# A change to a kernel

A Trainium2 kernel in Tile for eight cores. Each change is traced through the code before it is run; then its result is given, and at the end why.

## The inputs

From the reference program:

~~~python
kernel_name = 'mk_adj_preln_d2_adj_r2_54a78e'
~~~

The reference program's inputs, by name, type and shape, before any split over the cores:

~~~text
x: bfloat16 [8, 1024, 256]
adj: bfloat16 [8, 1024, 1024]
L0_gnn_W: bfloat16 [256, 512]
L1_gnn_W1: bfloat16 [512, 256]
L1_gnn_b1: bfloat16 [512]
L1_gnn_gamma: bfloat16 [512]
L1_gnn_beta: bfloat16 [512]
L1_gnn_W2: bfloat16 [256, 512]
L1_gnn_b2: bfloat16 [256]
~~~

## The kernel

This version passes the check below.

~~~python
from contextlib import ExitStack
from concourse import mybir, bass
from concourse.masks import make_identity
from concourse.libnrt import ArmIdentity
from concourse.kernels.custom_comms.operand import get_peer_info
ACT = mybir.ActivationFunctionType
ALU = mybir.AluOpType
dt = mybir.dt
BF, F32 = dt.bfloat16, dt.float32
ET = mybir.EngineType
NT, J4 = 8, 4
TINY = 1.1754944e-38
EPS = 1e-5
def input_shard_spec():
    b = ("core_a", "core_b", "hbm")
    return {"x": (b, None, None), "adj": (b, None, None)}
def _to_rank0(arm):
    base = arm.logical - arm.logical % 8
    for k in range(128):
        a = ArmIdentity(k, n=128)
        if a.logical == base:
            return get_peer_info(arm.pa, a.pa)
    raise AssertionError("rank 0 not found")
def kernel(tc, ins, outs):
    nc = tc.nc
    v, sc, gp, te = nc.vector, nc.scalar, nc.gpsimd, nc.tensor
    out = outs[0]
    x_d, adj_d = ins["x"], ins["adj"]
    with ExitStack() as es:
        sb = es.enter_context(tc.sbuf_pool(name="sb", bufs=1))
        sm = es.enter_context(tc.sbuf_pool(name="sm", bufs=4))
        sj = es.enter_context(tc.sbuf_pool(name="sj", bufs=1))
        psA = es.enter_context(tc.psum_pool(name="psA", bufs=4))
        psG = es.enter_context(tc.psum_pool(name="psG", bufs=1))
        def T(shape, d, name):
            return sb.tile([128] + list(shape), d, name=name)
        warm = T([2], F32, "warm")
        v.memset(warm[:], 1.0)
        eps_t = T([1], F32, "eps_t")
        v.memset(eps_t[:], EPS)
        sc.activation(warm[:, 1:2], warm[:, 0:1], ACT.Sqrt)
        ident = T([128], F32, "ident")
        make_identity(nc, ident[:])
        x_sb = [T([2, 256], BF, f"xin{J}") for J in range(4)]
        xv = x_d[0].rearrange("(J p b) f -> J p b f", p=128, b=2)
        for J in range(4):
            nc.sync.dma_start(out=x_sb[J][:], in_=xv[J])
        W0 = T([2, 512], BF, "W0")
        nc.sync.dma_start(out=W0[:], in_=ins["L0_gnn_W"].rearrange("(ob p) k -> p ob k", p=128))
        adj = [T([2, 1024], BF, f"adj{J}") for J in range(4)]
        av = adj_d[0].rearrange("(J p b) e -> J p b e", p=128, b=2)
        for J in range(4):
            nc.sync.dma_start(out=adj[J][:], in_=av[J])
        W1 = T([2, 2, 256], BF, "W1")
        nc.sync.dma_start(out=W1[:], in_=ins["L1_gnn_W1"].rearrange("(hb p b) o -> p hb b o", p=128, b=2))
        W2 = T([2, 512], BF, "W2")
        nc.sync.dma_start(out=W2[:], in_=ins["L1_gnn_W2"].rearrange("(ob p) k -> p ob k", p=128))
        b1b = T([2, 2], BF, "b1b")
        gam = T([512], BF, "gam")
        bet = T([512], BF, "bet")
        b2b = T([256], BF, "b2b")
        gp.dma_start(out=gam[:], in_=ins["L1_gnn_gamma"][:].partition_broadcast(128))
        gp.dma_start(out=bet[:], in_=ins["L1_gnn_beta"][:].partition_broadcast(128))
        gp.dma_start(out=b2b[:], in_=ins["L1_gnn_b2"][:].partition_broadcast(128))
        gp.dma_start(out=b1b[:], in_=ins["L1_gnn_b1"].rearrange("(hb p b) -> p hb b", p=128, b=2))
        b1f = T([4], F32, "b1f")
        gp.tensor_copy(b1f[:], b1b[:].rearrange("p a b -> p (a b)"))
        ones = T([1], BF, "ones")
        gp.memset(ones[:], 1.0)
        def ptile():
            return psA.tile([128, 512], F32, name="w")
        def transpose_pairs(dst_ps, src_bf):
            te.transpose(dst_ps, src_bf.bitcast(F32), ident[:])
        def xt(t):
            return x_sb[t // 2][:, t % 2, :]
        mv1 = T([NT, 2], F32, "mv1")
        rs1 = T([NT], F32, "rs1")
        nm1 = T([NT], F32, "nm1")
        h1 = T([NT, 256], BF, "h1")
        hT = T([NT, 128, 2], BF, "hT")
        def ln_stats(src, mv):
            st = sm.tile([128, 6], F32, name="st")
            v.bn_stats(st[:], src)
            v.bn_aggr(mv, st[:])
        def ln_finish(mv, rs, nm, n):
            sd = sm.tile([128, n], F32, name="sd")
            sc.activation(sd[:], mv[:, :, 1], ACT.Sqrt, bias=eps_t[:, 0:1])
            v.reciprocal(rs, sd[:])
            v.scalar_tensor_tensor(nm, mv[:, :, 0], -1.0, rs, op0=ALU.mult, op1=ALU.mult)
        for J in range(4):
            for b in range(2):
                t = 2 * J + b
                ln_stats(xt(t), mv1[:, t, :])
            s = slice(2 * J, 2 * J + 2)
            ln_finish(mv1[:, s, :], rs1[:, s], nm1[:, s], 2)
            for b in range(2):
                t = 2 * J + b
                sc.activation(h1[:, t, :], xt(t), ACT.Relu, bias=nm1[:, t:t + 1], scale=rs1[:, t:t + 1])
        WT = T([2, 256, 2], BF, "WT")
        pw = ptile()
        for kb in range(2):
            for ob in range(2):
                transpose_pairs(pw[:, (kb * 2 + ob) * 128:(kb * 2 + ob + 1) * 128], W0[:, ob, kb * 256:(kb + 1) * 256])
        v.tensor_copy(WT[:].rearrange("p k o b -> p (k o b)").bitcast(F32), pw[:])
        z = T([NT, 257], BF, "z")
        gp.memset(z[:, :, 256:257], 1.0)
        u = T([NT, 256], F32, "u")
        for g4 in range(2):
            ph = ptile()
            for k in range(4):
                transpose_pairs(ph[:, k * 128:(k + 1) * 128], h1[:, g4 * 4 + k, :])
            v.tensor_copy(hT[:, g4 * 4:g4 * 4 + 4].rearrange("p t n b -> p (t n b)").bitcast(F32), ph[:])
        for t in range(NT):
            puz = ptile()
            for b in range(2):
                te.matmul(puz[:], lhsT=hT[:, t, :, b], rhs=WT[:, :, :, b].rearrange("p k o -> p (k o)"),
                          start=b == 0, stop=b == 1)
            sc.copy(u[:, t, :], puz[:, 0:256])
            v.tensor_copy(z[:, t, 0:256], puz[:, 256:512])
        adjT = [T([4, 128, 2], BF, f"adjT{t}") for t in range(NT)]
        H = [T([4, 128, 2], BF, f"H{t}") for t in range(NT)]
        HT = [T([4, 128, 2], BF, f"HT{t}") for t in range(NT)]
        for t in range(NT):
            pa = ptile()
            for Jp in range(4):
                transpose_pairs(pa[:, Jp * 128:(Jp + 1) * 128], adj[t // 2][:, t % 2, Jp * 256:(Jp + 1) * 256])
            dst = adjT[t][:].rearrange("p j i b -> p (j i b)").bitcast(F32)
            if t % 2:
                v.tensor_copy(dst, pa[:])
            else:
                sc.copy(dst, pa[:])
            v.tensor_scalar(H[t][:].rearrange("p j i b -> p (j i b)"), adj[t // 2][:, t % 2, :], 0.0, None,
                            op0=ALU.not_equal)
        x1 = T([NT, 256], F32, "x1")
        base = u
        h2 = T([NT, 256], BF, "h2")
        mv2 = T([NT, 2], F32, "mv2")
        rs2 = T([NT], F32, "rs2")
        nm2 = T([NT], F32, "nm2")
        rdeg = T([NT], F32, "rdeg")
        cnt = psA.tile([128, 512], F32, name="w")
        G = [psG.tile([128, 2, 256], F32, name=f"g{k}") for k in range(4)]
        def acc_mm(Gs, e, rhs, c, first, last):
            te.matmul(Gs[e // 2][:, e % 2, :], lhsT=H[c][:, e // 2, :, e % 2], rhs=rhs,
                      start=first and e % 2 == 0, stop=last, skip_group_check=True)
        for t in range(NT):
            pg = ptile()
            for tp in range(NT):
                te.matmul(pg[:, 0:257], lhsT=adjT[t][:, tp // 2, :, tp % 2], rhs=z[:, tp, :],
                          start=tp == 0, stop=tp == NT - 1)
            v.tensor_scalar(rdeg[:, t:t + 1], pg[:, 256:257], 1e-6, None, op0=ALU.max)
            v.reciprocal(rdeg[:, t:t + 1], rdeg[:, t:t + 1])
            tmp = sm.tile([128, 256], F32, name="tmp")
            v.scalar_tensor_tensor(tmp[:], pg[:, 0:256], rdeg[:, t:t + 1], u[:, t, :], op0=ALU.mult, op1=ALU.add)
            v.scalar_tensor_tensor(x1[:, t, :], tmp[:], 0.0, xt(t), op0=ALU.max, op1=ALU.add)
            ln_stats(x1[:, t, :], mv2[:, t, :])
            ln_finish(mv2[:, t:t + 1, :], rs2[:, t:t + 1], nm2[:, t:t + 1], 1)
            sc.activation(h2[:, t, :], x1[:, t, :], ACT.Relu, bias=nm2[:, t:t + 1], scale=rs2[:, t:t + 1])
            gp.tensor_tensor(base[:, t, :], x1[:, t, :], b2b[:], op=ALU.add)
            gp.tensor_tensor(base[:, t, :], base[:, t, :], h2[:, t, :], op=ALU.add)
        CG = 4
        for c in range(CG):
            for e in range(NT):
                acc_mm(G, e, h2[:, c, :], c, c == 0, False)
        for e in range(NT):
            for c in range(CG, NT):
                acc_mm(G, e, h2[:, c, :], c, False, c == NT - 1)
        for e in range(NT):
            for c in range(NT):
                te.matmul(cnt[:, e:e + 1], lhsT=H[c][:, e // 2, :, e % 2], rhs=ones[:],
                          start=c == 0 and e == 0, stop=c == NT - 1, skip_group_check=True)
        Be = T([NT], F32, "Be")
        v.tensor_scalar(Be[:], cnt[:, 0:NT], 1.0, None, op0=ALU.max)
        v.reciprocal(Be[:], Be[:])
        for t in range(NT):
            v.tensor_scalar(HT[t][:].rearrange("p j i b -> p (j i b)"),
                            adjT[t][:].rearrange("p j i b -> p (j i b)"), 0.0, None, op0=ALU.not_equal)
        m = T([NT, 257], BF, "m")
        gp.tensor_copy(m[:, :, 256:257].rearrange("p (j b) o -> p j (b o)", b=2), adjT[0][:, :, 0, :])
        def evac_edges(Gs, dst, w):
            for e in range(NT):
                if e % 2:
                    v.tensor_scalar(dst[:, e, 0:256], Gs[e // 2][:, e % 2, :], Be[:, e:e + 1], None, op0=ALU.mult)
                else:
                    sc.activation(dst[:, e, 0:256], Gs[e // 2][:, e % 2, :], ACT.Copy, scale=Be[:, e:e + 1])
        evac_edges(G, m, 257)
        W1T = T([4, 128, 2], BF, "W1T")
        pw1 = ptile()
        for hb in range(2):
            for b in range(2):
                k = hb * 2 + b
                transpose_pairs(pw1[:, k * 128:(k + 1) * 128], W1[:, hb, b, :])
        v.tensor_copy(W1T[:].rearrange("p k i b -> p (k i b)").bitcast(F32), pw1[:])
        gW = T([2, 512], F32, "gW")
        gWc = T([2, 512], BF, "gWc")
        S = T([2], F32, "S")
        tcol = T([2], F32, "tcol")
        for ob in range(2):
            junk = sj.tile([128, 512], F32, name="tmp2")
            v.scalar_tensor_tensor(gW[:, ob, :], W2[:, ob, :], 1.0, gam[:], op0=ALU.mult, op1=ALU.mult,
                                   accum_out=S[:, ob:ob + 1])
            v.scalar_tensor_tensor(junk[:], W2[:, ob, :], 1.0, bet[:], op0=ALU.mult, op1=ALU.mult,
                                   accum_out=tcol[:, ob:ob + 1])
        v.tensor_scalar(S[:], S[:], 1.0 / 512, None, op0=ALU.mult)
        for ob in range(2):
            v.tensor_scalar(gWc[:, ob, :], gW[:, ob, :], S[:, ob:ob + 1], None, op0=ALU.subtract)
        W2T = T([2, 257, 2], BF, "W2T")
        gp.memset(W2T[:, :, 256, :], 1.0 / 512)
        pw2 = ptile()
        for hb in range(2):
            for ob in range(2):
                k = hb * 2 + ob
                transpose_pairs(pw2[:, k * 128:(k + 1) * 128], gWc[:, ob, hb * 256:(hb + 1) * 256])
        v.tensor_copy(W2T[:, :, 0:256, :].rearrange("p h o b -> p h (o b)").bitcast(F32),
                      pw2[:].rearrange("p (h o) -> p h o", h=2))
        t_bc = T([256], F32, "t_bc")
        pt = ptile()
        for ob in range(2):
            te.matmul(pt[:, ob * 128:(ob + 1) * 128], lhsT=tcol[:, ob:ob + 1].to_broadcast([128, 128]), rhs=ident[:],
                      start=ob == 0, stop=ob == 1, skip_group_check=True)
        v.tensor_copy(t_bc[:], pt[:, 0:256])
        Dn = T([NT], F32, "Dn")
        q = h1
        qT = hT
        r = T([4, 1024], BF, "r")
        r2 = T([4, 1024], BF, "r2")
        for t in range(NT):
            pq = ptile()
            for e in range(NT):
                te.matmul(pq[:, 0:257], lhsT=HT[t][:, e // 2, :, e % 2], rhs=m[:, e, :],
                          start=e == 0, stop=e == NT - 1)
            pos = sm.tile([128, 1], F32, name="pos")
            rec = sm.tile([128, 1], F32, name="rec")
            v.tensor_scalar(rec[:], pq[:, 256:257], TINY, None, op0=ALU.max)
            v.tensor_scalar(pos[:], pq[:, 256:257], 0.0, None, op0=ALU.is_gt)
            v.reciprocal(rec[:], rec[:])
            v.tensor_tensor(Dn[:, t:t + 1], rec[:], pos[:], op=ALU.mult)
            sc.activation(q[:, t, :], pq[:, 0:256], ACT.Copy, scale=Dn[:, t:t + 1])
        for g4 in range(2):
            pT = ptile()
            for k in range(4):
                transpose_pairs(pT[:, k * 128:(k + 1) * 128], q[:, g4 * 4 + k, :])
            v.tensor_copy(qT[:, g4 * 4:g4 * 4 + 4].rearrange("p t n b -> p (t n b)").bitcast(F32), pT[:])
            cs = slice(g4 * 512, g4 * 512 + 512)
            for k in range(4):
                py = ptile()
                for b in range(2):
                    te.matmul(py[:], lhsT=W1T[:, k, :, b],
                              rhs=qT[:, g4 * 4:g4 * 4 + 4, :, b].rearrange("p t n -> p (t n)"),
                              start=b == 0, stop=b == 1)
                sc.activation(r[:, k, cs], py[:], ACT.Relu, bias=b1f[:, k:k + 1])
                v.tensor_tensor(r2[:, k, cs], r[:, k, cs], r[:, k, cs], op=ALU.mult)
        xw2 = T([NT, 256], BF, "xw2")
        for t in range(NT):
            px = ptile()
            ts = slice(t * 128, t * 128 + 128)
            for k in range(4):
                te.matmul(px[:, 0:257], lhsT=r[:, k, ts], rhs=W2T[:, k // 2, :, k % 2], start=k == 0, stop=k == 3,
                          skip_group_check=True)
            for k in range(4):
                te.matmul(px[:, 257:258], lhsT=r2[:, k, ts], rhs=ones[:], start=False, stop=k == 3,
                          skip_group_check=True)
            mean = sm.tile([128, 4], F32, name="mean")
            v.tensor_copy(mean[:, 0:2], px[:, 256:258])
            v.tensor_tensor(mean[:, 2:3], mean[:, 0:1], mean[:, 0:1], op=ALU.mult)
            v.scalar_tensor_tensor(mean[:, 3:4], mean[:, 1:2], 1.0 / 512, mean[:, 2:3], op0=ALU.mult,
                                   op1=ALU.subtract)
            v.tensor_scalar(mean[:, 3:4], mean[:, 3:4], 0.0, None, op0=ALU.max)
            sd = sm.tile([128, 1], F32, name="sd3")
            sc.activation(sd[:], mean[:, 3:4], ACT.Sqrt, bias=eps_t[:, 0:1])
            v.reciprocal(sd[:], sd[:])
            v.scalar_tensor_tensor(xw2[:, t, :], px[:, 0:256], sd[:], t_bc[:], op0=ALU.mult, op1=ALU.add)
        G2 = [psG.tile([128, 2, 256], F32, name=f"g{k}") for k in range(4)]
        for c in range(CG):
            for e in range(NT):
                acc_mm(G2, e, xw2[:, c, :], c, c == 0, False)
        for e in range(NT):
            for c in range(CG, NT):
                acc_mm(G2, e, xw2[:, c, :], c, False, c == NT - 1)
        m2 = T([NT, 256], BF, "m2")
        evac_edges(G2, m2, 256)
        o_sb = [T([2, 256], BF, f"o{J}") for J in range(4)]
        recv = [T([8, 2, 256], BF, f"recv{J}") for J in range(4)]
        for t in range(NT):
            po = ptile()
            for e in range(NT):
                te.matmul(po[:, 0:256], lhsT=HT[t][:, e // 2, :, e % 2], rhs=m2[:, e, :],
                          start=e == 0, stop=e == NT - 1)
            v.scalar_tensor_tensor(o_sb[t // 2][:, t % 2, :], po[:, 0:256], Dn[:, t:t + 1], base[:, t, :],
                                   op0=ALU.mult, op1=ALU.add)
        ov = out.rearrange("r (J p b) f -> J p r b f", p=128, b=2)
        with tc.collective(replica_groups=[list(range(8))], shared_outs=[a[:] for a in recv], sems=4) as cc:
            for arm in tc.SwitchCoreId([ET.Pool], n=128):
                rank = arm.logical % 8
                if rank:
                    peer = _to_rank0(arm)
                    for J in range(4):
                        cc.remote_dma(recv[J][:, rank], o_sb[J][:], remote_sem=cc.sems[J],
                                      pid=peer.peer_pid, routing_id=peer.peer_routing_id,
                                      dma_engine_mask=peer.peer_dma_mask)
                else:
                    cc.wait_entry_barrier(synchronizes=[recv[0][:]])
                    total = 0
                    for k in range(128):
                        a = ArmIdentity(k, n=128)
                        if a.logical // 8 == arm.logical // 8 and a.logical != arm.logical:
                            total += bin(get_peer_info(a.pa, arm.pa).peer_dma_mask).count("1")
                    for J in range(4):
                        cc.wait_inc(cc.sems[J], total, acquire=[recv[J][:]])
            pid = nc.sync.partition_id()
            with tc.If(pid == 0):
                for J in range(4):
                    nc.sync.dma_start(out=ov[J][:, 0], in_=o_sb[J][:])
                    nc.sync.dma_start(out=ov[J][:, 1:8], in_=recv[J][:, 1:8])
~~~

## The check

Each version is built for the chip and then run in the instruction-level simulator with its race detector on. The run must end, and the outputs must be finite and agree with the reference within bounds. A version can fail by a data race, a semaphore race, a deadlock, NaN or inf, wrong values, a read of memory that it has not written, or a refusal by the build. The simulator fills memory that was never written with NaN and refuses most reads of bytes that still belong to an earlier tile. Tile gives a tile its slot at its first write; tiles of one tag take their slots in the order in which the code first writes them, while other ready work may be reordered; a deadlock over slots is found when the kernel is built.

## Change 1, to the kernel above

~~~diff
--- before.py
+++ after.py
@@ -23,61 +23,75 @@
     raise AssertionError("rank 0 not found")
 def kernel(tc, ins, outs):
     nc = tc.nc
+    with tc.manual_schedule(engines={ET.PE}):
+        _compute(tc, nc, ins, outs)
+def _compute(tc, nc, ins, outs):
     v, sc, gp, te = nc.vector, nc.scalar, nc.gpsimd, nc.tensor
     out = outs[0]
-    x_d, adj_d = ins["x"], ins["adj"]
     with ExitStack() as es:
         sb = es.enter_context(tc.sbuf_pool(name="sb", bufs=1))
         sm = es.enter_context(tc.sbuf_pool(name="sm", bufs=4))
-        sj = es.enter_context(tc.sbuf_pool(name="sj", bufs=1))
         psA = es.enter_context(tc.psum_pool(name="psA", bufs=4))
         psG = es.enter_context(tc.psum_pool(name="psG", bufs=1))
         def T(shape, d, name):
             return sb.tile([128] + list(shape), d, name=name)
-        warm = T([2], F32, "warm")
-        v.memset(warm[:], 1.0)
+        def ptile():
+            return psA.tile([128, 512], F32, name="w")
+        def gtile(k):
+            return psG.tile([128, 2, 256], F32, name=f"g{k}")
+        wrm = T([256], BF, "wrm")
+        v.memset(wrm[:], 1.0)
         eps_t = T([1], F32, "eps_t")
         v.memset(eps_t[:], EPS)
-        sc.activation(warm[:, 1:2], warm[:, 0:1], ACT.Sqrt)
+        act_w = T([1], F32, "act_w")
+        sc.activation(act_w[:], eps_t[:], ACT.Sqrt)
         ident = T([128], F32, "ident")
         make_identity(nc, ident[:])
         x_sb = [T([2, 256], BF, f"xin{J}") for J in range(4)]
-        xv = x_d[0].rearrange("(J p b) f -> J p b f", p=128, b=2)
+        xv = ins["x"][0].rearrange("(J p b) f -> J p b f", p=128, b=2)
         for J in range(4):
             nc.sync.dma_start(out=x_sb[J][:], in_=xv[J])
         W0 = T([2, 512], BF, "W0")
         nc.sync.dma_start(out=W0[:], in_=ins["L0_gnn_W"].rearrange("(ob p) k -> p ob k", p=128))
         adj = [T([2, 1024], BF, f"adj{J}") for J in range(4)]
-        av = adj_d[0].rearrange("(J p b) e -> J p b e", p=128, b=2)
+        av = ins["adj"][0].rearrange("(J p b) e -> J p b e", p=128, b=2)
         for J in range(4):
             nc.sync.dma_start(out=adj[J][:], in_=av[J])
         W1 = T([2, 2, 256], BF, "W1")
         nc.sync.dma_start(out=W1[:], in_=ins["L1_gnn_W1"].rearrange("(hb p b) o -> p hb b o", p=128, b=2))
         W2 = T([2, 512], BF, "W2")
         nc.sync.dma_start(out=W2[:], in_=ins["L1_gnn_W2"].rearrange("(ob p) k -> p ob k", p=128))
-        b1b = T([2, 2], BF, "b1b")
-        gam = T([512], BF, "gam")
-        bet = T([512], BF, "bet")
         b2b = T([256], BF, "b2b")
-        gp.dma_start(out=gam[:], in_=ins["L1_gnn_gamma"][:].partition_broadcast(128))
-        gp.dma_start(out=bet[:], in_=ins["L1_gnn_beta"][:].partition_broadcast(128))
-        gp.dma_start(out=b2b[:], in_=ins["L1_gnn_b2"][:].partition_broadcast(128))
-        gp.dma_start(out=b1b[:], in_=ins["L1_gnn_b1"].rearrange("(hb p b) -> p hb b", p=128, b=2))
-        b1f = T([4], F32, "b1f")
-        gp.tensor_copy(b1f[:], b1b[:].rearrange("p a b -> p (a b)"))
+        nc.sync.dma_start(out=b2b[:], in_=ins["L1_gnn_b2"][:].partition_broadcast(128))
+        par = T([3, 2, 2], BF, "par")
+        for k, nm in enumerate(("L1_gnn_b1", "L1_gnn_gamma", "L1_gnn_beta")):
+            nc.sync.dma_start(out=par[:, k], in_=ins[nm].rearrange("(hb p b) -> p hb b", p=128, b=2))
+        parf = T([3, 4], F32, "parf")
+        gp.tensor_copy(parf[:].rearrange("p k h -> p (k h)"), par[:].rearrange("p k h b -> p (k h b)"))
+        gmS = T([4], BF, "gmS")
+        gp.tensor_scalar(gmS[:], parf[:, 1, :], 1.0 / 512, None, op0=ALU.mult)
         ones = T([1], BF, "ones")
         gp.memset(ones[:], 1.0)
-        def ptile():
-            return psA.tile([128, 512], F32, name="w")
-        def transpose_pairs(dst_ps, src_bf):
+        pwarm = ptile()
+        for k in range(14):
+            te.matmul(pwarm[:, 0:256], lhsT=wrm[:, 0:128], rhs=wrm[:], start=True, stop=True)
+        def tr(dst_ps, src_bf):
             te.transpose(dst_ps, src_bf.bitcast(F32), ident[:])
         def xt(t):
             return x_sb[t // 2][:, t % 2, :]
+        def adjrow(t):
+            return adj[t // 2][:, t % 2, :]
         mv1 = T([NT, 2], F32, "mv1")
         rs1 = T([NT], F32, "rs1")
         nm1 = T([NT], F32, "nm1")
         h1 = T([NT, 256], BF, "h1")
         hT = T([NT, 128, 2], BF, "hT")
+        WT = T([2, 256, 2], BF, "WT")
+        uz = T([NT, 513], BF, "uz")
+        gp.memset(uz[:, :, 512:513], 1.0)
+        adjT = [T([4, 128, 2], BF, f"adjT{t}") for t in range(NT)]
+        H = [T([4, 128, 2], BF, f"H{t}") for t in range(NT)]
+        HT = T([NT, 4, 128, 2], BF, "HT")
         def ln_stats(src, mv):
             st = sm.tile([128, 6], F32, name="st")
             v.bn_stats(st[:], src)
@@ -87,160 +101,187 @@
             sc.activation(sd[:], mv[:, :, 1], ACT.Sqrt, bias=eps_t[:, 0:1])
             v.reciprocal(rs, sd[:])
             v.scalar_tensor_tensor(nm, mv[:, :, 0], -1.0, rs, op0=ALU.mult, op1=ALU.mult)
-        for J in range(4):
-            for b in range(2):
-                t = 2 * J + b
+        def ln1(J):
+            for t in (2 * J, 2 * J + 1):
                 ln_stats(xt(t), mv1[:, t, :])
             s = slice(2 * J, 2 * J + 2)
             ln_finish(mv1[:, s, :], rs1[:, s], nm1[:, s], 2)
+            for t in (2 * J, 2 * J + 1):
+                sc.activation(h1[:, t, :], xt(t), ACT.Relu, bias=nm1[:, t:t + 1], scale=rs1[:, t:t + 1])
+        def h1T(J):
+            ph = ptile()
+            for k in range(2):
+                tr(ph[:, k * 128:(k + 1) * 128], h1[:, J * 2 + k, :])
+            v.tensor_copy(hT[:, J * 2:J * 2 + 2].rearrange("p t n b -> p (t n b)").bitcast(F32), ph[:, 0:256])
+        def uzmm(t):
+            pu = ptile()
             for b in range(2):
-                t = 2 * J + b
-                sc.activation(h1[:, t, :], xt(t), ACT.Relu, bias=nm1[:, t:t + 1], scale=rs1[:, t:t + 1])
-        WT = T([2, 256, 2], BF, "WT")
+                te.matmul(pu[:], lhsT=hT[:, t, :, b], rhs=WT[:, :, :, b].rearrange("p k o -> p (k o)"),
+                          start=b == 0, stop=b == 1)
+            if t % 3 == 2:
+                v.tensor_copy(uz[:, t, 0:512], pu[:])
+            else:
+                sc.copy(uz[:, t, 0:512], pu[:])
+        def adj_T(t):
+            pa = gtile(t % 4)[:].rearrange("p a b -> p (a b)")
+            for Jp in range(4):
+                tr(pa[:, Jp * 128:(Jp + 1) * 128], adjrow(t)[:, Jp * 256:(Jp + 1) * 256])
+            dst = adjT[t][:].rearrange("p j i b -> p (j i b)").bitcast(F32)
+            if t % 2:
+                v.tensor_copy(dst, pa)
+            else:
+                sc.copy(dst, pa)
+        def mkH(t):
+            v.tensor_scalar(H[t][:].rearrange("p j i b -> p (j i b)"), adjrow(t), 0.0, None, op0=ALU.not_equal)
+        def mkHT(t):
+            v.tensor_scalar(HT[:, t].rearrange("p j i b -> p (j i b)"),
+                            adjT[t][:].rearrange("p j i b -> p (j i b)"), 0.0, None, op0=ALU.not_equal)
+        for J in range(4):
+            ln1(J)
         pw = ptile()
         for kb in range(2):
             for ob in range(2):
-                transpose_pairs(pw[:, (kb * 2 + ob) * 128:(kb * 2 + ob + 1) * 128], W0[:, ob, kb * 256:(kb + 1) * 256])
-        v.tensor_copy(WT[:].rearrange("p k o b -> p (k o b)").bitcast(F32), pw[:])
-        z = T([NT, 257], BF, "z")
-        gp.memset(z[:, :, 256:257], 1.0)
-        u = T([NT, 256], F32, "u")
-        for g4 in range(2):
-            ph = ptile()
-            for k in range(4):
-                transpose_pairs(ph[:, k * 128:(k + 1) * 128], h1[:, g4 * 4 + k, :])
-            v.tensor_copy(hT[:, g4 * 4:g4 * 4 + 4].rearrange("p t n b -> p (t n b)").bitcast(F32), ph[:])
-        for t in range(NT):
-            puz = ptile()
-            for b in range(2):
-                te.matmul(puz[:], lhsT=hT[:, t, :, b], rhs=WT[:, :, :, b].rearrange("p k o -> p (k o)"),
-                          start=b == 0, stop=b == 1)
-            sc.copy(u[:, t, :], puz[:, 0:256])
-            v.tensor_copy(z[:, t, 0:256], puz[:, 256:512])
-        adjT = [T([4, 128, 2], BF, f"adjT{t}") for t in range(NT)]
-        H = [T([4, 128, 2], BF, f"H{t}") for t in range(NT)]
-        HT = [T([4, 128, 2], BF, f"HT{t}") for t in range(NT)]
-        for t in range(NT):
-            pa = ptile()
-            for Jp in range(4):
-                transpose_pairs(pa[:, Jp * 128:(Jp + 1) * 128], adj[t // 2][:, t % 2, Jp * 256:(Jp + 1) * 256])
-            dst = adjT[t][:].rearrange("p j i b -> p (j i b)").bitcast(F32)
-            if t % 2:
-                v.tensor_copy(dst, pa[:])
-            else:
-                sc.copy(dst, pa[:])
-            v.tensor_scalar(H[t][:].rearrange("p j i b -> p (j i b)"), adj[t // 2][:, t % 2, :], 0.0, None,
-                            op0=ALU.not_equal)
+                k = kb * 2 + ob
+                tr(pw[:, k * 128:(k + 1) * 128], W0[:, ob, kb * 256:(kb + 1) * 256])
+        sc.copy(WT[:].rearrange("p k o b -> p (k o b)").bitcast(F32), pw[:])
+        h1T(0)
+        h1T(1)
+        for t in range(4):
+            uzmm(t)
+        h1T(2)
+        adj_T(0)
+        h1T(3)
+        adj_T(1)
+        for t in range(4, 8):
+            uzmm(t)
+        adj_T(2)
+        adj_T(3)
         x1 = T([NT, 256], F32, "x1")
-        base = u
+        base = T([NT, 256], F32, "base")
         h2 = T([NT, 256], BF, "h2")
         mv2 = T([NT, 2], F32, "mv2")
         rs2 = T([NT], F32, "rs2")
         nm2 = T([NT], F32, "nm2")
-        rdeg = T([NT], F32, "rdeg")
-        cnt = psA.tile([128, 512], F32, name="w")
-        G = [psG.tile([128, 2, 256], F32, name=f"g{k}") for k in range(4)]
-        def acc_mm(Gs, e, rhs, c, first, last):
-            te.matmul(Gs[e // 2][:, e % 2, :], lhsT=H[c][:, e // 2, :, e % 2], rhs=rhs,
-                      start=first and e % 2 == 0, stop=last, skip_group_check=True)
-        for t in range(NT):
+        deg = T([NT], F32, "deg")
+        def agg(t):
             pg = ptile()
             for tp in range(NT):
-                te.matmul(pg[:, 0:257], lhsT=adjT[t][:, tp // 2, :, tp % 2], rhs=z[:, tp, :],
+                te.matmul(pg[:, 0:257], lhsT=adjT[t][:, tp // 2, :, tp % 2], rhs=uz[:, tp, 256:513],
                           start=tp == 0, stop=tp == NT - 1)
-            v.tensor_scalar(rdeg[:, t:t + 1], pg[:, 256:257], 1e-6, None, op0=ALU.max)
-            v.reciprocal(rdeg[:, t:t + 1], rdeg[:, t:t + 1])
+            v.tensor_scalar(deg[:, t:t + 1], pg[:, 256:257], 1e-6, None, op0=ALU.max)
+            v.reciprocal(deg[:, t:t + 1], deg[:, t:t + 1])
             tmp = sm.tile([128, 256], F32, name="tmp")
-            v.scalar_tensor_tensor(tmp[:], pg[:, 0:256], rdeg[:, t:t + 1], u[:, t, :], op0=ALU.mult, op1=ALU.add)
+            v.scalar_tensor_tensor(tmp[:], pg[:, 0:256], deg[:, t:t + 1], uz[:, t, 0:256], op0=ALU.mult,
+                                   op1=ALU.add)
             v.scalar_tensor_tensor(x1[:, t, :], tmp[:], 0.0, xt(t), op0=ALU.max, op1=ALU.add)
             ln_stats(x1[:, t, :], mv2[:, t, :])
             ln_finish(mv2[:, t:t + 1, :], rs2[:, t:t + 1], nm2[:, t:t + 1], 1)
             sc.activation(h2[:, t, :], x1[:, t, :], ACT.Relu, bias=nm2[:, t:t + 1], scale=rs2[:, t:t + 1])
             gp.tensor_tensor(base[:, t, :], x1[:, t, :], b2b[:], op=ALU.add)
             gp.tensor_tensor(base[:, t, :], base[:, t, :], h2[:, t, :], op=ALU.add)
-        CG = 4
-        for c in range(CG):
+        def acc_mm(Gs, e, rhs, c, first, last):
+            te.matmul(Gs[e // 2][:, e % 2, :], lhsT=H[c][:, e // 2, :, e % 2], rhs=rhs,
+                      start=first and e % 2 == 0, stop=last, skip_group_check=True)
+        def gc(Gs, src, c):
             for e in range(NT):
-                acc_mm(G, e, h2[:, c, :], c, c == 0, False)
+                acc_mm(Gs, e, src[:, c, :], c, c == 0, False)
+        def ge(Gs, src, cs, after=None):
+            for e in range(NT):
+                for c in cs:
+                    acc_mm(Gs, e, src[:, c, :], c, False, c == cs[-1])
+                if after:
+                    after(e)
+        for t in range(4):
+            mkH(t)
+        agg(0)
+        adj_T(4)
+        agg(1)
+        adj_T(5)
+        mkH(4)
+        mkH(5)
+        agg(2)
+        adj_T(6)
+        agg(3)
+        adj_T(7)
+        mkH(6)
+        mkH(7)
+        G = [gtile(k) for k in range(4)]
+        junk = T([NT, 128], BF, "junk")
+        cnt = T([NT], F32, "cnt")
+        gc(G, h2, 0)
+        for t in range(4, 8):
+            agg(t)
+            if t < 7:
+                gc(G, h2, t - 3)
+            mkHT(2 * t - 8)
+            mkHT(2 * t - 7)
         for e in range(NT):
-            for c in range(CG, NT):
-                acc_mm(G, e, h2[:, c, :], c, False, c == NT - 1)
-        for e in range(NT):
-            for c in range(NT):
-                te.matmul(cnt[:, e:e + 1], lhsT=H[c][:, e // 2, :, e % 2], rhs=ones[:],
-                          start=c == 0 and e == 0, stop=c == NT - 1, skip_group_check=True)
+            sc.activation(junk[:], HT[:, :, e // 2, :, e % 2], ACT.Copy, accum_out=cnt[:, e:e + 1])
         Be = T([NT], F32, "Be")
-        v.tensor_scalar(Be[:], cnt[:, 0:NT], 1.0, None, op0=ALU.max)
+        v.tensor_scalar(Be[:], cnt[:], 1.0, None, op0=ALU.max)
         v.reciprocal(Be[:], Be[:])
-        for t in range(NT):
-            v.tensor_scalar(HT[t][:].rearrange("p j i b -> p (j i b)"),
-                            adjT[t][:].rearrange("p j i b -> p (j i b)"), 0.0, None, op0=ALU.not_equal)
         m = T([NT, 257], BF, "m")
         gp.tensor_copy(m[:, :, 256:257].rearrange("p (j b) o -> p j (b o)", b=2), adjT[0][:, :, 0, :])
-        def evac_edges(Gs, dst, w):
-            for e in range(NT):
+        def edge_evac(Gs, dst):
+            def f(e):
+                src = Gs[e // 2][:, e % 2, :]
                 if e % 2:
-                    v.tensor_scalar(dst[:, e, 0:256], Gs[e // 2][:, e % 2, :], Be[:, e:e + 1], None, op0=ALU.mult)
+                    v.tensor_scalar(dst[:, e, 0:256], src, Be[:, e:e + 1], None, op0=ALU.mult)
                 else:
-                    sc.activation(dst[:, e, 0:256], Gs[e // 2][:, e % 2, :], ACT.Copy, scale=Be[:, e:e + 1])
-        evac_edges(G, m, 257)
+                    sc.activation(dst[:, e, 0:256], src, ACT.Copy, scale=Be[:, e:e + 1])
+            return f
+        gc(G, h2, 4)
+        gc(G, h2, 5)
+        ge(G, h2, (6, 7), edge_evac(G, m))
         W1T = T([4, 128, 2], BF, "W1T")
         pw1 = ptile()
-        for hb in range(2):
-            for b in range(2):
-                k = hb * 2 + b
-                transpose_pairs(pw1[:, k * 128:(k + 1) * 128], W1[:, hb, b, :])
+        for k in range(4):
+            tr(pw1[:, k * 128:(k + 1) * 128], W1[:, k // 2, k % 2, :])
         v.tensor_copy(W1T[:].rearrange("p k i b -> p (k i b)").bitcast(F32), pw1[:])
-        gW = T([2, 512], F32, "gW")
-        gWc = T([2, 512], BF, "gWc")
-        S = T([2], F32, "S")
-        tcol = T([2], F32, "tcol")
-        for ob in range(2):
-            junk = sj.tile([128, 512], F32, name="tmp2")
-            v.scalar_tensor_tensor(gW[:, ob, :], W2[:, ob, :], 1.0, gam[:], op0=ALU.mult, op1=ALU.mult,
-                                   accum_out=S[:, ob:ob + 1])
-            v.scalar_tensor_tensor(junk[:], W2[:, ob, :], 1.0, bet[:], op0=ALU.mult, op1=ALU.mult,
-                                   accum_out=tcol[:, ob:ob + 1])
-        v.tensor_scalar(S[:], S[:], 1.0 / 512, None, op0=ALU.mult)
-        for ob in range(2):
-            v.tensor_scalar(gWc[:, ob, :], gW[:, ob, :], S[:, ob:ob + 1], None, op0=ALU.subtract)
-        W2T = T([2, 257, 2], BF, "W2T")
-        gp.memset(W2T[:, :, 256, :], 1.0 / 512)
+        W2T = T([2, 256, 2], BF, "W2T")
+        gWT = T([2, 256, 2], BF, "gWT")
         pw2 = ptile()
         for hb in range(2):
             for ob in range(2):
                 k = hb * 2 + ob
-                transpose_pairs(pw2[:, k * 128:(k + 1) * 128], gWc[:, ob, hb * 256:(hb + 1) * 256])
-        v.tensor_copy(W2T[:, :, 0:256, :].rearrange("p h o b -> p h (o b)").bitcast(F32),
-                      pw2[:].rearrange("p (h o) -> p h o", h=2))
+                tr(pw2[:, k * 128:(k + 1) * 128], W2[:, ob, hb * 256:(hb + 1) * 256])
+        sc.copy(W2T[:].rearrange("p h o b -> p (h o b)").bitcast(F32), pw2[:])
+        def w2prep():
+            pst = ptile()
+            S_bc = T([256], F32, "S_bc")
+            for j in range(2):
+                for k in range(4):
+                    col = gmS[:, k:k + 1] if j == 0 else par[:, 2, k // 2, k % 2:k % 2 + 1]
+                    te.matmul(pst[:, j * 256:(j + 1) * 256], lhsT=col.to_broadcast([128, 128]),
+                              rhs=W2T[:, k // 2, :, k % 2], start=j == 0 and k == 0, stop=k == 3,
+                              skip_group_check=True)
+            sc.copy(S_bc[:], pst[:, 0:256])
+            sc.copy(t_bc[:], pst[:, 256:512])
+            for k in range(4):
+                v.scalar_tensor_tensor(gWT[:, k // 2, :, k % 2], W2T[:, k // 2, :, k % 2], parf[:, 1, k:k + 1],
+                                       S_bc[:], op0=ALU.mult, op1=ALU.subtract)
         t_bc = T([256], F32, "t_bc")
-        pt = ptile()
-        for ob in range(2):
-            te.matmul(pt[:, ob * 128:(ob + 1) * 128], lhsT=tcol[:, ob:ob + 1].to_broadcast([128, 128]), rhs=ident[:],
-                      start=ob == 0, stop=ob == 1, skip_group_check=True)
-        v.tensor_copy(t_bc[:], pt[:, 0:256])
         Dn = T([NT], F32, "Dn")
-        q = h1
-        qT = hT
+        q = T([NT, 256], BF, "q")
+        qT = T([NT, 128, 2], BF, "qT")
         r = T([4, 1024], BF, "r")
         r2 = T([4, 1024], BF, "r2")
-        for t in range(NT):
+        def qmm(t):
             pq = ptile()
             for e in range(NT):
-                te.matmul(pq[:, 0:257], lhsT=HT[t][:, e // 2, :, e % 2], rhs=m[:, e, :],
+                te.matmul(pq[:, 0:257], lhsT=HT[:, t, e // 2, :, e % 2], rhs=m[:, e, :],
                           start=e == 0, stop=e == NT - 1)
-            pos = sm.tile([128, 1], F32, name="pos")
             rec = sm.tile([128, 1], F32, name="rec")
             v.tensor_scalar(rec[:], pq[:, 256:257], TINY, None, op0=ALU.max)
-            v.tensor_scalar(pos[:], pq[:, 256:257], 0.0, None, op0=ALU.is_gt)
             v.reciprocal(rec[:], rec[:])
-            v.tensor_tensor(Dn[:, t:t + 1], rec[:], pos[:], op=ALU.mult)
+            v.tensor_scalar(Dn[:, t:t + 1], pq[:, 256:257], 0.0, rec[:], op0=ALU.is_gt, op1=ALU.mult)
             sc.activation(q[:, t, :], pq[:, 0:256], ACT.Copy, scale=Dn[:, t:t + 1])
-        for g4 in range(2):
+        def q_T(g4):
             pT = ptile()
             for k in range(4):
-                transpose_pairs(pT[:, k * 128:(k + 1) * 128], q[:, g4 * 4 + k, :])
+                tr(pT[:, k * 128:(k + 1) * 128], q[:, g4 * 4 + k, :])
             v.tensor_copy(qT[:, g4 * 4:g4 * 4 + 4].rearrange("p t n b -> p (t n b)").bitcast(F32), pT[:])
+        def y1(g4):
             cs = slice(g4 * 512, g4 * 512 + 512)
             for k in range(4):
                 py = ptile()
@@ -248,67 +289,106 @@
                     te.matmul(py[:], lhsT=W1T[:, k, :, b],
                               rhs=qT[:, g4 * 4:g4 * 4 + 4, :, b].rearrange("p t n -> p (t n)"),
                               start=b == 0, stop=b == 1)
-                sc.activation(r[:, k, cs], py[:], ACT.Relu, bias=b1f[:, k:k + 1])
+                if k % 2:
+                    v.tensor_scalar(r[:, k, cs], py[:], parf[:, 0, k:k + 1], 0.0, op0=ALU.add, op1=ALU.max)
+                else:
+                    sc.activation(r[:, k, cs], py[:], ACT.Relu, bias=parf[:, 0, k:k + 1])
                 v.tensor_tensor(r2[:, k, cs], r[:, k, cs], r[:, k, cs], op=ALU.mult)
+        rs3 = T([NT], F32, "rs3")
+        def stats(g4):
+            pst = ptile()
+            for k in range(4):
+                for j in range(2):
+                    for i in range(4):
+                        t = g4 * 4 + i
+                        src = (r, r2)[j]
+                        te.matmul(pst[:, j * 4 + i:j * 4 + i + 1], lhsT=src[:, k, t * 128:t * 128 + 128],
+                                  rhs=ones[:], start=k == 0 and j == 0 and i == 0, stop=k == 3,
+                                  skip_group_check=True)
+            mom = sm.tile([128, 2, 4], F32, name="mom")
+            var = sm.tile([128, 4], F32, name="var")
+            v.tensor_scalar(mom[:], pst[:, 0:8].rearrange("p (j i) -> p j i", j=2), 1.0 / 512, None, op0=ALU.mult)
+            v.tensor_tensor(var[:], mom[:, 0, :], mom[:, 0, :], op=ALU.mult)
+            v.tensor_tensor(var[:], mom[:, 1, :], var[:], op=ALU.subtract)
+            v.tensor_scalar(var[:], var[:], 0.0, None, op0=ALU.max)
+            sc.activation(var[:], var[:], ACT.Sqrt, bias=eps_t[:, 0:1])
+            v.reciprocal(rs3[:, g4 * 4:g4 * 4 + 4], var[:])
         xw2 = T([NT, 256], BF, "xw2")
-        for t in range(NT):
+        def xw2mm(t):
             px = ptile()
-            ts = slice(t * 128, t * 128 + 128)
-            for k in range(4):
-                te.matmul(px[:, 0:257], lhsT=r[:, k, ts], rhs=W2T[:, k // 2, :, k % 2], start=k == 0, stop=k == 3,
-                          skip_group_check=True)
-            for k in range(4):
-                te.matmul(px[:, 257:258], lhsT=r2[:, k, ts], rhs=ones[:], start=False, stop=k == 3,
-                          skip_group_check=True)
-            mean = sm.tile([128, 4], F32, name="mean")
-            v.tensor_copy(mean[:, 0:2], px[:, 256:258])
-            v.tensor_tensor(mean[:, 2:3], mean[:, 0:1], mean[:, 0:1], op=ALU.mult)
-            v.scalar_tensor_tensor(mean[:, 3:4], mean[:, 1:2], 1.0 / 512, mean[:, 2:3], op0=ALU.mult,
-                                   op1=ALU.subtract)
-            v.tensor_scalar(mean[:, 3:4], mean[:, 3:4], 0.0, None, op0=ALU.max)
-            sd = sm.tile([128, 1], F32, name="sd3")
-            sc.activation(sd[:], mean[:, 3:4], ACT.Sqrt, bias=eps_t[:, 0:1])
-            v.reciprocal(sd[:], sd[:])
-            v.scalar_tensor_tensor(xw2[:, t, :], px[:, 0:256], sd[:], t_bc[:], op0=ALU.mult, op1=ALU.add)
-        G2 = [psG.tile([128, 2, 256], F32, name=f"g{k}") for k in range(4)]
-        for c in range(CG):
-            for e in range(NT):
-                acc_mm(G2, e, xw2[:, c, :], c, c == 0, False)
-        for e in range(NT):
-            for c in range(CG, NT):
-                acc_mm(G2, e, xw2[:, c, :], c, False, c == NT - 1)
+            for k in range(4):
+                te.matmul(px[:, 0:256], lhsT=r[:, k, t * 128:t * 128 + 128], rhs=gWT[:, k // 2, :, k % 2],
+                          start=k == 0, stop=k == 3)
+            return px
+        def xw2ev(t, px):
+            v.scalar_tensor_tensor(xw2[:, t, :], px[:, 0:256], rs3[:, t:t + 1], t_bc[:], op0=ALU.mult, op1=ALU.add)
+        for t in range(5):
+            qmm(t)
+            if t == 0:
+                w2prep()
+        q_T(0)
+        for t in range(5, 8):
+            qmm(t)
+        y1(0)
+        q_T(1)
+        px = xw2mm(0)
+        stats(0)
+        xw2ev(0, px)
+        xw2ev(1, xw2mm(1))
+        y1(1)
+        xw2ev(2, xw2mm(2))
+        xw2ev(3, xw2mm(3))
+        stats(1)
+        G2 = [gtile(k) for k in range(4)]
+        xw2ev(4, xw2mm(4))
+        gc(G2, xw2, 0)
+        xw2ev(5, xw2mm(5))
+        gc(G2, xw2, 1)
+        xw2ev(6, xw2mm(6))
+        gc(G2, xw2, 2)
+        xw2ev(7, xw2mm(7))
+        gc(G2, xw2, 3)
         m2 = T([NT, 256], BF, "m2")
-        evac_edges(G2, m2, 256)
-        o_sb = [T([2, 256], BF, f"o{J}") for J in range(4)]
-        recv = [T([8, 2, 256], BF, f"recv{J}") for J in range(4)]
+        ge(G2, xw2, (4, 5, 6, 7), edge_evac(G2, m2))
+        chunks = [(0, 1), (1, 1), (2, 2), (4, 2), (6, 2)]
+        where = {t0 + i: (k, i) for k, (t0, n) in enumerate(chunks) for i in range(n)}
+        o_sb = [T([n, 256], BF, f"o{t0}") for t0, n in chunks]
+        recv = [T([8, n, 256], BF, f"recv{t0}") for t0, n in chunks]
         for t in range(NT):
             po = ptile()
             for e in range(NT):
-                te.matmul(po[:, 0:256], lhsT=HT[t][:, e // 2, :, e % 2], rhs=m2[:, e, :],
+                te.matmul(po[:, 0:256], lhsT=HT[:, t, e // 2, :, e % 2], rhs=m2[:, e, :],
                           start=e == 0, stop=e == NT - 1)
-            v.scalar_tensor_tensor(o_sb[t // 2][:, t % 2, :], po[:, 0:256], Dn[:, t:t + 1], base[:, t, :],
+            k, i = where[t]
+            v.scalar_tensor_tensor(o_sb[k][:, i, :], po[:, 0:256], Dn[:, t:t + 1], base[:, t, :],
                                    op0=ALU.mult, op1=ALU.add)
         ov = out.rearrange("r (J p b) f -> J p r b f", p=128, b=2)
-        with tc.collective(replica_groups=[list(range(8))], shared_outs=[a[:] for a in recv], sems=4) as cc:
+        def dst(k, lo, hi):
+            t0, n = chunks[k]
+            return ov[t0 // 2][:, lo:hi, t0 % 2:t0 % 2 + n, :]
+        with tc.collective(replica_groups=[list(range(8))], shared_outs=[a[:] for a in recv],
+                           sems=len(chunks)) as cc:
             for arm in tc.SwitchCoreId([ET.Pool], n=128):
                 rank = arm.logical % 8
                 if rank:
                     peer = _to_rank0(arm)
-                    for J in range(4):
-                        cc.remote_dma(recv[J][:, rank], o_sb[J][:], remote_sem=cc.sems[J],
+                    for k in range(len(chunks)):
+                        cc.remote_dma(recv[k][:, rank], o_sb[k][:], remote_sem=cc.sems[k],
                                       pid=peer.peer_pid, routing_id=peer.peer_routing_id,
                                       dma_engine_mask=peer.peer_dma_mask)
                 else:
                     cc.wait_entry_barrier(synchronizes=[recv[0][:]])
                     total = 0
-                    for k in range(128):
-                        a = ArmIdentity(k, n=128)
+                    for a in (ArmIdentity(k, n=128) for k in range(128)):
                         if a.logical // 8 == arm.logical // 8 and a.logical != arm.logical:
                             total += bin(get_peer_info(a.pa, arm.pa).peer_dma_mask).count("1")
-                    for J in range(4):
-                        cc.wait_inc(cc.sems[J], total, acquire=[recv[J][:]])
+                    for k in range(len(chunks)):
+                        cc.wait_inc(cc.sems[k], total, acquire=[recv[k][:]])
             pid = nc.sync.partition_id()
             with tc.If(pid == 0):
-                for J in range(4):
-                    nc.sync.dma_start(out=ov[J][:, 0], in_=o_sb[J][:])
-                    nc.sync.dma_start(out=ov[J][:, 1:8], in_=recv[J][:, 1:8])
+                nc.sync.dma_start(out=dst(0, 0, 1), in_=o_sb[0][:].unsqueeze(1))
+                nc.sync.dma_start(out=dst(1, 0, 1), in_=o_sb[1][:].unsqueeze(1))
+                for k in range(len(chunks)):
+                    nc.sync.dma_start(out=dst(k, 1, 8), in_=recv[k][:, 1:8])
+                    if k > 1:
+                        nc.sync.dma_start(out=dst(k, 0, 1), in_=o_sb[k][:].unsqueeze(1))
~~~

### Trace

1. The hunks in order.
- `tc.manual_schedule(engines={ET.PE})` wraps the body, so TensorE keeps code order.
- Helpers `ptile` (psA tag "w", 4 slots) and `gtile` (psG g0..g3, one bank each). `wrm`, `act_w` and `pwarm` are new.
- b1, gamma and beta go to `par`, `parf`, `gmS`; b2 is loaded on sync.
- `u` and `z` merge into `uz` [8,513] bf16; `HT` becomes one tile.
- Adjacency transposes move to g0..g3; `base`, `q`, `qT` get own tiles.
- The count moves from TensorE to `sc.activation(... accum_out=cnt)`.
- Edge evacuation is interleaved with `ge`.
- gamma, beta and W2 preparation move to `w2prep`; moments move to `stats`; the order of q, y1 and xw2 is new.
- Output has five chunks, `recv` sizes n=1,1,2,2,2, and five semaphores.

2. psA slots under fixed TensorE order. Can a matmul wait for a slot whose reader needs a later matmul? `pwarm` has only TensorE writers, so its release needs nothing later. In `px = xw2mm(0); stats(0); xw2ev(0, px)` the reader of `px` needs `rs3[:, 0:1]`, which needs the matmuls of `stats(0)`. Two slots are live out of four, and the second's reader (`mom`) does not need `px`. `xw2mm(1)` follows with its own slot. `stats(1)` is complete in code order before `xw2mm(4)`. The other `ptile` users are evacuated before the next dependent matmul. No cycle over psA.

3. psG slots. `adj_T(0..3)` write g0..g3; `adj_T(4)` takes g0 after `adj_T(0)`'s `sc.copy`, and `adj_T(7)` takes g3 after t=3's DVE copy. `G` is first written at `gc(G, h2, 0)`, later in TensorE order than `adj_T(7)`. It waits only for copies of transposes already issued. `G2` is first written after `xw2ev(4, ...)`, and `G`'s last readers write `m`, which `qmm` reads before that. The old slots drain; no deadlock here.

4. Edge accumulation and its flags. Columns c for G: 0 first, then t=4,5,6 give c=1,2,3; then 4, 5, and (6,7) in `ge`. Each c occurs once. At c=0, e=0 starts bank g0 and clears its bits; e=1 has `start` false and overwrites its clear half, as the Trainium skill's PSUM page states for disjoint columns. c=5 adds. For G2, c=0..3 come by `gc`, and 4..7 by `ge`. The last stop is at `cs[-1]`=7 both times.

5. Bank conflict in `ge`: after e=0 the ACT reads half 0 of g0, then e=1 matmuls write half 1 of the same bank. The tile is one tensor in one bank, and Tile serializes any same-bank pair of two engines within a tensor. So e=1's matmul waits for e=0's evacuation, and e=1's DVE read follows that matmul. For e=2 the bank is g1. Does this wait loop? Evacuation 0 needs `Be`, from `cnt`, from `HT`, from `adjT[0..7]`, all on earlier TensorE work. It costs time but closes.

6. The count. `adjT[t]` has partition p = edge 256J+2p+b and column i = node, so `HT[:, :, e // 2, :, e % 2]` is [128, 8, 128], the incidence of edge e over 1024 nodes. `junk` is the same shape. The accumulator sums fp32 along the free dimension into `cnt[:, e:e+1]`, F32, so there is no low-precision sum. `mkHT(2t-8)`, `mkHT(2t-7)` for t=4..7 write slices 0..7 before this read. `Be` keeps its max with 1.0.

7. `uz`: matmul columns 0:512 are u then z as before, and column 512 is set by `gp.memset`. `agg` reads 256:513, which is z and the ones column, 257 wide; the addend is 0:256. u is now rounded to bf16, a relative error near 2^-9, which inputs and h2 already carry. First trip t=0 reads `uz[:, 0..7]`; all eight `uzmm` precede it.

8. LayerNorm folding. `gmS` = gamma/512, and `W2T[p, hb, o, b]` is W2[o, hb*256+2p+b]; `par[:, k, hb, b]` has the same index. j=0 fills columns 0:256 with S[o], j=1 fills 256:512 with sum beta·W2. Only j=0,k=0 starts; j=1's columns have clear bits and overwrite at k=0. `gWT` = gamma·W2 − S. Then sum r·gWT = sum r·gamma·W2 − mean·sum gamma·W2, as the old `gWc` gave. `t_bc` is assigned before `w2prep` is called, although the closure is defined earlier. gmS and par are bf16, as is W2T, so the operands agree.

9. `stats`: order k, j, i; only (0,0,0) starts, the seven other columns overwrite at k=0, and k=1..3 add. Columns 0..3 are sums of r, 4..7 sums of r². `mom` divides both by 512; var = mom1 − mean², clamped at 0, then Sqrt with eps. `rs3[4:8]` at g4=1. No NaN arises. `Dn`: `is_gt` gives 0 or 1, times `rec` of at most about 8.5e37, finite.

10. Operands. `gp.tensor_scalar` and `gp.tensor_copy` touch SBUF only. Each DVE op has at most one PSUM tensor. `r` at odd k is (py + b1) max 0 from `parf[:, 0, k:k+1]`, equal to Relu. The new sync loads have no cast or transpose.

11. SBUF bytes per partition: inputs and constants 28512; h1, hT, WT, uz 18464; adjT, H, HT 49152; x1, base, h2, mv2, rs2, nm2 and deg 20640; junk, cnt, Be, m 6240; W1T, W2T, gWT and two broadcasts 8192; q, qT, Dn 8224; r, r2, rs3, xw2 20512; m2, outputs 8192; recv 32768; sm 4736. The sum is 205632, below about 208 KiB. PSUM is 4 + 4 banks.

12. Output. `where` gives t=0→(0,0), 1→(1,0), 2→(2,0), 7→(4,1). `dst(1,1,8)` is ov[0], b=1:2; `dst(4,1,8)` is ov[3], b=0:2. Shapes [128,7,n,256] match `recv[k][:, 1:8]`, ranks 1..7. Each chunk has its own semaphore and `acquire`; the total counts engine bits and does not depend on n.

13. No failing access was found. The riskiest new access is TensorE writing the other half of a bank under evacuation in `ge`; Tile's same-bank ordering closes it. What remains is unseen builder behaviour around the manual order and the accumulator output. The forecast is a pass.

Verdict before the run: it passes the check (chance of passing: 80 in 100).

### Result

The version passed the check.

## Why change 1 passed

A near version read memory that it had not written, or went out of bounds:

~~~text
concourse.bass_interp.WorkerFailure: Worker process crashed during simulation: 1 (exit code 1), 2 (exit code 1), 3 (exit code 1), 4 (exit code 1), 5 (exit code 1), 6 (exit code 1), 7 (exit code 1), 8 (exit code 1)
Worker 1 raised RuntimeError: Attempt to read data for sbuf tensor rs3_670 (id: 106) accessed memory that's uninitialized
(The other workers' errors are in this exception's `raised`, and on stderr.)
~~~

From that version to this one:

~~~diff
--- before.py
+++ after.py
@@ -320,4 +320,6 @@
                 te.matmul(px[:, 0:256], lhsT=r[:, k, t * 128:t * 128 + 128], rhs=gWT[:, k // 2, :, k % 2],
                           start=k == 0, stop=k == 3)
+            return px
+        def xw2ev(t, px):
             v.scalar_tensor_tensor(xw2[:, t, :], px[:, 0:256], rs3[:, t:t + 1], t_bc[:], op0=ALU.mult, op1=ALU.add)
         for t in range(5):
@@ -330,19 +332,20 @@
         y1(0)
         q_T(1)
-        xw2mm(0)
+        px = xw2mm(0)
         stats(0)
-        xw2mm(1)
+        xw2ev(0, px)
+        xw2ev(1, xw2mm(1))
         y1(1)
-        xw2mm(2)
-        xw2mm(3)
+        xw2ev(2, xw2mm(2))
+        xw2ev(3, xw2mm(3))
         stats(1)
         G2 = [gtile(k) for k in range(4)]
-        xw2mm(4)
+        xw2ev(4, xw2mm(4))
         gc(G2, xw2, 0)
-        xw2mm(5)
+        xw2ev(5, xw2mm(5))
         gc(G2, xw2, 1)
-        xw2mm(6)
+        xw2ev(6, xw2mm(6))
         gc(G2, xw2, 2)
-        xw2mm(7)
+        xw2ev(7, xw2mm(7))
         gc(G2, xw2, 3)
         m2 = T([NT, 256], BF, "m2")
~~~

A place easily broken, as the near version shows, is `rs3`, the row scale that `stats(g4)` now computes for four row tiles at once. The replaced loop made its own `sd` for each `t` just before using it. Now `v.reciprocal(rs3[:, g4 * 4:g4 * 4 + 4], var[:])` must come in the code before every read of those columns.

Here it does. `px = xw2mm(0)` only issues matmuls and returns the PSUM tile. `stats(0)` then writes columns 0 to 3, and `xw2ev(0, px)` reads `rs3[:, 0:1]` after it. `xw2ev(1..3)` follow the same write, and `xw2ev(4..7)` follow `stats(1)`, which writes columns 4 to 7.

In the near version the scaling stood inside `xw2mm`, and `xw2mm(0)` came before `stats(0)`. Tile derives read-after-write from the access history, so a read coded before its only writer gets no wait for it. The message names `rs3` and says uninitialized. The column is not named, but only `xw2mm(0)` reads ahead of its writer there, so column 0 is the likely one.

Holding `px` across `stats(0)` keeps two "w" tiles live out of `bufs=4`. The moments read `pst`, not `px`, so TensorE's fixed order closes no cycle.

On a chip. No chip run of this version is shown, and a pass in the simulator leaves that open.

The trace in hindsight. Step 2 came nearest: it says the reader of `px` "needs `rs3[:, 0:1]`, which needs the matmuls of `stats(0)`". It used that order only to rule out a slot deadlock. Step 9 gives the columns written at `g4=1`, but no step lists each `xw2ev` read after its write, and step 13 ranks the `ge` bank sharing as riskiest instead. The recount agrees: with 32-byte padding SBUF comes to 205632 bytes, below about 208 KiB, and PSUM to 4 + 4 banks. The pass settles the doubt step 13 left about the manual order and the accumulator output, for the build and the simulator only.

To carry over. When per-tile statistics are batched and the matmul is issued ahead of them, check that every read of the shared result stands in the code after the batch that writes its columns, and that the held PSUM tile leaves a free slot for the batch.
